# A change to a kernel

A Trainium2 kernel in raw Bass. Each change is traced through the code before it is run; then its result is given, and at the end why.

## The inputs

The reference program's inputs, by name, type and shape:

~~~text
x: float32 [1024, 512]
src: int32 [16384]
dst: int32 [16384]
L0_gnn_W: float32 [512, 512]
L0_gnn_b: float32 [512]
L0_mix_W_in: float32 [512, 512]
L0_mix_b_in: float32 [512]
L0_mix_Wq: float32 [64, 32]
L0_mix_Wk: float32 [64, 32]
L0_mix_Wv: float32 [64, 64]
L0_mix_W_out: float32 [512, 512]
L0_mix_b_out: float32 [512]
L0_ffn_gate_w: float32 [512, 16]
L0_ffn_w1: float32 [16, 512, 256]
L0_ffn_b1: float32 [16, 256]
L0_ffn_w2: float32 [16, 256, 512]
L0_ffn_b2: float32 [16, 512]
L0_ffn_sw1: float32 [512, 256]
L0_ffn_sb1: float32 [256]
L0_ffn_sw2: float32 [256, 512]
L0_ffn_sb2: float32 [512]
L1_gnn_wc: float32 [512, 512]
L1_gnn_wn: float32 [512, 512]
L1_gnn_bias: float32 [512]
L1_mix_w_qkv: float32 [512, 1536]
L1_mix_w_proj: float32 [512, 512]
L1_mix_b_proj: float32 [512]
L1_ffn_Wg: float32 [512, 64]
L1_ffn_bg: float32 [64]
L1_ffn_W1: float32 [64, 512, 256]
L1_ffn_b1: float32 [64, 256]
L1_ffn_W2: float32 [64, 256, 512]
L1_ffn_b2: float32 [64, 512]
L1_ffn_gamma: float32 [512]
L1_ffn_beta: float32 [512]
~~~

## The kernel

This version passes the check below. Parts that the changes do not touch are left out, as marked.

~~~python
from contextlib import ExitStack
import concourse.bass as bass
from concourse import mybir
ALU = mybir.AluOpType
ACT = mybir.ActivationFunctionType
AX_X = mybir.AxisListType.X
F32 = mybir.dt.float32
F32R = mybir.dt.float32r
F16 = mybir.dt.float16
BF16 = mybir.dt.bfloat16
I32 = mybir.dt.int32
U32 = mybir.dt.uint32
RMAX = bass.bass_isa.ReduceOp.max
ds = bass.ds
P = 128
N = 1024
D = 512
NE = 16384
T = N // P
K = D // P
HEADS = 8
DH = D // HEADS
SLICE = 32
GRP = 4 * P
NG = NE // GRP
SHIFT = NG * T
HID = 256
HJ = HID // P
E0 = 16
CAP = N // E0
E1 = 64
C = 80
NC = -(-N // C)
U = 4
MAXT = E1 + (2 * N - E1) // C + U
MAXT -= MAXT % U
EPS = 1e-5
EXACT = 2048
def build(nc, A, out):
    with ExitStack() as ctx:
        def sb(name, shape, dt=F32):
            return ctx.enter_context(nc.sbuf_tensor(name, shape, dt))
        def rounded(name, shape):
            return nc.alloc_sbuf_tensor_at(name, shape, F32R, offset=-(-nc.sbuf_base // 32) * 32)
# ... lines 45 to 56 left out
        def S(name):
            name = name[:-1] if name[:-1] in adds else name
            if name not in sems:
                sems[name] = ctx.enter_context(nc.semaphore(name))
            return sems[name]
        def count(name, n):
            return S(name), n + (adds[name[:-1]] * int(name[-1]) if name[:-1] in adds else 0)
        toks = [nc.dram_tensor(f"tok{L}_scratch", (N, D), F32).ap() for L in range(2)]
        accs = [nc.dram_tensor(f"acc{b}_scratch", (N, D), F32).ap() for b in range(2)]
        chosen_d = nc.dram_tensor("chosen_scratch", (2 * N, D), F32).ap()
        X = sb("X", [P, T, D])
        XN = sb("XN", [P, T, D])
        XT = sb("XT", [P, K, N])
        H_lo = rounded("H_lo", [P, T, D])
        H = sb("H", [P, T, D])
        CT = sb("CT", [P, T, N])
        AT = rounded("AT", [P, T, N])
# ... lines 74 to 76 left out
        W = sb("W", [P, 4, K, D])
        BC = sb("BC", [P, 5, D])
        BG = sb("BG", [P, E1])
# ... lines 80 to 99 left out
        BDQ = sb("BDQ", [P, 2 * SLICE])
        BDK = sb("BDK", [P, 2 * SLICE])
        BDV = sb("BDV", [P, 2 * DH])
        GW = sb("GW", [P, K, E0 + E1])
# ... lines 104 to 110 left out
        most = sb("most", [P, 2])
# ... lines 112 to 119 left out
        KV = sb("KV", [P, D])
        PR = sb("PR", [P, T, E1])
# ... lines 122 to 141 left out
        PS = ctx.enter_context(nc.psum_tensor("PS", [P, 8, 512], F32))
# ... lines 143 to 155 left out
        XM = ATf[:, 0:4096].rearrange("p (c n) -> p c n", c=K)
        V = ATf[:, 4096:8192].rearrange("p (t n) -> p t n", t=T)
        Q = B1[:, :].rearrange("p (t n) -> p t n", t=T)
        OT = B1[:, :].rearrange("p (c n) -> p c n", c=K)
        KTr = XN[:, :, :].rearrange("p a b -> p (a b)").rearrange("p (c n) -> p c n", c=K)
        QT = KTr
        KR = H
        SHT = B1[:, 0:2048].rearrange("p (j n) -> p j n", j=HJ)
        PT = B1[0:E0, 2048:3072]
        PTW = B1[0:E0, 3072:4096]
        O1 = CTf[:, 0:512].rearrange("p (t e) -> p t e", t=T)
        O2 = CTf[:, 512:1024].rearrange("p (t e) -> p t e", t=T)
        MB = CTf[:, 1024:1280].bitcast(BF16).rearrange("p (t e) -> p t e", t=T)
        SWW = CTf[:, 1280:1792].rearrange("p (t e) -> p t e", t=T)
        SL = CTf[:, 1792:2304].rearrange("p (t e) -> p t e", t=T)
        SLT = CTf[:, 2304:2816].rearrange("p (t e) -> p t e", t=T)
        SWT = CTf[0:E1, 2816:3840]
# ... lines 173 to 176 left out
        EW = [ATf[:, u * 2048:(u + 1) * 2048] for u in range(U)]
        EW1 = [w[:, 0:1024].rearrange("p (k n) -> p k n", k=K) for w in EW]
        EW2 = [w[:, 1024:2048].rearrange("p (j n) -> p j n", j=HJ) for w in EW]
        def expert_space(f, n):
            g = [f[0:n, u * D:(u + 1) * D] for u in range(U)]
            at = U * D
            gt = [f[:, at + b * K * n:at + (b + 1) * K * n].rearrange("p (k n) -> p k n", k=K) for b in range(2)]
            at += 2 * K * n
            ht = [f[:, at + b * HJ * n:at + (b + 1) * HJ * n].rearrange("p (j n) -> p j n", j=HJ) for b in range(2)]
            return g, gt, ht
# ... lines 187 to 190 left out
        YG = [CTf[:, m * 2 * D:(m + 1) * 2 * D].rearrange("p (c n) -> p c n", c=2) for m in range(T)]
        rows = CTf[0:C, 7424:7424 + 3 * MAXT].rearrange("p (a e) -> p a e", e=MAXT)
        place_ge = Hf[:, 1024:1024 + 2 * T * NC].rearrange("p (a c) -> p a c", a=2 * T)
        RB = XT[:, :, :].rearrange("p a b -> p (a b)").rearrange("p (t n) -> p t n", t=T)
        lane_hot = Hf[:, 2048:4096].rearrange("p (a n) -> p a n", a=2 * T)[:, :, 0:C]
        tile_hot = CTf[:, 4096:4096 + 2 * T * MAXT].rearrange("p (a n) -> p a n", a=2 * T)
        def norm_banks(n):
            return (4, 5, 6) if n % 2 else (0, 1, 2, 3)
# ... lines 199 to 201 left out
        def _(sp):
            def rows2(dram, q):
                return dram.rearrange("(t p) d -> p t d", p=P)[:, 2 * q:2 * q + 2, :]
# ... lines 205 to 217 left out
            sp.dma_start(cols_sm[:, 192:196], A["L0_mix_b_in"].rearrange("(c p) -> p c", p=P),
                         allow_slow_non_contiguous=True).then_inc(S("bias_in"), 16)
            sp.dma_start(cols_sm[:, 196:198], A["L0_ffn_sb1"].rearrange("(c p) -> p c", p=P),
                         allow_slow_non_contiguous=True).then_inc(S("bias_in"), 16)
            sp.wait_ge(*count("bd_zero", 3))
            for h in range(2):
                r = slice(h * DH, (h + 1) * DH)
                sp.dma_start(BDQ[r, h * SLICE:(h + 1) * SLICE], A["L0_mix_Wq"]).then_inc(S("bd_in"), 16)
                sp.dma_start(BDK[r, h * SLICE:(h + 1) * SLICE], A["L0_mix_Wk"]).then_inc(S("bd_in"), 16)
                sp.dma_start(BDV[r, h * DH:(h + 1) * DH], A["L0_mix_Wv"]).then_inc(S("bd_in"), 16)
            sp.dma_start(W[:, 2], wv(A["L0_mix_W_out"])).then_inc(S("wout_in"), 16)
            sp.dma_start(GW[:, :, 0:E0], wv(A["L0_ffn_gate_w"])).then_inc(S("gate_in"), 16)
# ... lines 230 to 243 left out
            sp.wait_ge(*count("mix_ready0", T))
            sp.dma_start(W[:, 2], qkv[:, :, 2 * D:3 * D]).then_inc(S("wv_in"), 16)
            sp.wait_ge(*count("xn_ready1", T))
            sp.dma_start(toks[0].rearrange("(t p) d -> p t d", p=P), XN[:, :, :]).then_inc(S("tok_out"), 16)
            def load0(i, u):
                e = U * i + u
                sp.dma_start(EW1[u], A["L0_ffn_w1"][ds(e, 1)].rearrange("a (k p) n -> p (a k) n", p=P)
                             ).then_inc(S(f"ew{u}_in0"), 16)
                sp.dma_start(EW2[u], A["L0_ffn_w2"][ds(e, 1)].rearrange("a (k p) n -> p (a k) n", p=P)
                             ).then_inc(S(f"ew{u}_in0"), 16)
# ... lines 254 to 263 left out
            for q in range(T // 2):
                for b, dst in enumerate((X, XN)):
                    sp.dma_start(dst[:, 2 * q:2 * q + 2, :], rows2(accs[b], q)).then_inc(S(f"x_in{q}"), 16)
            sp.wait_ge(*count("shared_ready", T))
            sp.dma_start(W[:, 0], qkv[:, :, D:2 * D]).then_inc(S("wk_in"), 16)
            sp.wait_ge(*count("h_ready1", T))
# ... lines 270 to 276 left out
            sp.wait_ge(*count("xn_ready3", T))
            sp.dma_start(toks[1].rearrange("(t p) d -> p t d", p=P), XN[:, :, :]).then_inc(S("tok_out"), 16)
            sp.wait_ge(*count("table_ready", 3))
            turns = sp.value_load(trow_i[0:1, P:P + 1], min_val=3, max_val=MAXT // U)
            def load1(i, u):
                e = sp.value_load(trow_i[0:1, ds(U * i + u, 1)], min_val=0, max_val=E1 - 1)
                sp.dma_start(EW1[u], A["L1_ffn_W1"][ds(e, 1)].rearrange("a (k p) n -> p (a k) n", p=P)
                             ).then_inc(S(f"ew{u}_in1"), 16)
                sp.dma_start(EW2[u], A["L1_ffn_W2"][ds(e, 1)].rearrange("a (k p) n -> p (a k) n", p=P)
                             ).then_inc(S(f"ew{u}_in1"), 16)
# ... lines 287 to 303 left out
        def _(pool):
# ... lines 305 to 307 left out
            pool.memset(BDK[:, :], 0.0).then_inc(S("bd_zero"), 1)
            pool.memset(BDV[:, :], 0.0).then_inc(S("bd_zero"), 1)
            pool.memset(onescol[:, :], 1.0).then_inc(S("consts"), 1)
            pool.memset(ones_b[:, :], 1.0).then_inc(S("consts"), 1)
# ... lines 312 to 323 left out
            def bias(n, row):
                for m in range(T):
                    pool.wait_ge(*count(f"xn_ready{n}", m + 1))
                    pool.tensor_tensor(X[:, m, :], X[:, m, :], BC[:, row, :], ALU.add).then_inc(S(f"x_biased{n}"), 1)
            pool.wait_ge(*count("bias_in", 16 * 8))
            bias(0, 1)
            pool.tensor_tensor(BC[:, 3, :], BC[:, 3, :], BC[:, 4, :], ALU.add).then_inc(S("biases_added"), 1)
            for m in range(T):
                pool.wait_ge(*count("h_done0", m + 1))
                pool.tensor_tensor(H[:, m, :], H[:, m, :], BC[:, 0, :], ALU.add).then_inc(S("h_biased"), 1)
            pool.wait_ge(*count("most_part", 1))
            pool.partition_all_reduce(most[:, 1:2], most[:, 0:1], P, RMAX).then_inc(S("most_all"), 1)
            pool.wait_ge(*count("most_all", 1))
            pool.tensor_copy(most_i[:, :], most[0:1, 1:2]).then_inc(S("most_ready"), 1)
            bias(1, 2)
            def gather0(i, u):
                e = U * i + u
                pool.tensor_copy(icur[0:CAP, u:u + 1], ic0[:, ds(e, 1)]).then_inc(S("icur_set"), 1)
                pool.wait_ge(*count("icur_set", e + 1))
                pool.sem_inc(S("pool_passed"))
                pool.indirect_dma_start(G0[u], None, toks[0], bass.IndirectOffsetOnAxis(ap=icur[0:CAP, u:u + 1], axis=0)
                                        ).then_inc(S(f"g{u}_in0"), 16)
            def scatter0(i, u):
                e = U * i + u
                b = u % 2
                pool.wait_ge(*count(f"scattered{b}", 16 * (U // 2 * i + u // 2)))
                pool.tensor_copy(iout[0:CAP, u:u + 1], ic0[:, ds(e, 1)]).then_inc(S("iout_set"), 1)
                pool.wait_ge(*count("iout_set", e + 1))
                pool.wait_ge(*count("ey_done0", e + 1))
                pool.sem_inc(S("pool_passed"))
                pool.indirect_dma_start(accs[b], bass.IndirectOffsetOnAxis(ap=iout[0:CAP, u:u + 1], axis=0), Y0[b], None,
                                        compute_op=ALU.add).then_inc(S(f"scattered{b}"), 16)
            pool.wait_ge(*count("ic0_ready", 1))
            pool.wait_ge(*count("tok_out", 16))
            pool.wait_ge(*count("mix_ready0", T))
            for u in range(U):
# ... lines 360 to 367 left out
            for m in range(T):
                if m == 0:
                    pool.wait_ge(*count("ey_ready0", E0))
                pool.tensor_copy(AT[:, m, :], CT[:, m, :]).then_inc(S("counts_rounded"), 1)
            pool.wait_ge(*count("biases_added", 1))
            bias(2, 3)
            pool.wait_ge(*count("late_in", 48))
            bias(3, 1)
            def gather1(i, u, first=False):
                e = U * i + u
                if not first:
                    pool.wait_ge(*count(f"g{u}_in1", 16 * i))
                    pool.wait_ge(*count("eT_ready1", e + (1 - U)))
                pool.tensor_copy(icur[0:C, u:u + 1], rows_i[:, 0, ds(e, 1)]).then_inc(S("rows_set"), 1)
                pool.wait_ge(*count("rows_set", e + 1))
                pool.sem_inc(S("pool_passed"))
                pool.indirect_dma_start(G1[u], None, toks[1], bass.IndirectOffsetOnAxis(ap=icur[0:C, u:u + 1], axis=0),
                                        bounds_check=N - 1, oob_is_err=False).then_inc(S(f"g{u}_in1"), 16)
            def scatter1(i, u):
                e = U * i + u
                pool.wait_ge(*count(f"y1_out{u}", 16 * i))
                pool.tensor_copy(iout[0:C, u:u + 1], rows_i[:, 1, ds(e, 1)]).then_inc(S("outs_set"), 1)
                pool.wait_ge(*count("outs_set", e + 1))
                pool.wait_ge(*count("ey_done1", e + 1))
                pool.sem_inc(S("pool_passed"))
                pool.indirect_dma_start(chosen_d, bass.IndirectOffsetOnAxis(ap=iout[0:C, u:u + 1], axis=0), Y1[u], None,
                                        bounds_check=2 * N - 1, oob_is_err=False).then_inc(S(f"y1_out{u}"), 16)
            pool.wait_ge(*count("rows_ready", 1))
            pool.wait_ge(*count("table_ready", 3))
            pool.wait_ge(*count("tok_out", 32))
            turns = pool.value_load(trow_i[0:1, P:P + 1], min_val=3, max_val=MAXT // U)
            for u in range(U):
# ... lines 400 to 409 left out
        def _(act):
            def norm_root(n, m):
                act.wait_ge(*count(f"var_ready{n}", m + 1))
                act.activation(sd[:, m:m + 1], mv[:, m, 1:2], ACT.Sqrt, bias=epsc[:, 0:1]).then_inc(S(f"sd_ready{n}"), 1)
            def evict_xT(n, m):
                act.wait_ge(*count(f"xT_ready{n}", m + 1))
                act.activation(XT[:, :, m * P:(m + 1) * P],
                               PS[:, norm_banks(n)[m % len(norm_banks(n))], :].rearrange("p (k n) -> p k n", k=K), ACT.Copy
                               ).then_inc(S(f"xT_done{n}"), 1)
            def norm(n, lag):
                for m in range(T + lag):
                    if m < T:
                        norm_root(n, m)
                    if m >= lag:
                        evict_xT(n, m - lag)
            act.wait_ge(*count("consts", 8))
            for k in range(K):
                act.wait_ge(*count("wT_ready", k + 1))
                act.activation(W[:, 3, k, :], PS[:, 4 + k, :], ACT.Copy).then_inc(S("wT_done"), 1)
            norm(0, 1)
            act.wait_ge(*count("grow_ready", 1))
            def evict_h(m):
                act.wait_ge(*count("h_ready0", m + 1))
                act.activation(H[:, m, :], PS[:, 4 + m % 3, :], ACT.Copy).then_inc(S("h_done0"), 1)
            start = 0
            for m in range(T):
# ... lines 436 to 470 left out
            def exp_q(L):
                for t in range(T):
                    w = HEADS * (SLICE if L == 0 else DH)
                    act.wait_ge(*count(f"q_shifted{L}", t + 1))
                    act.activation(Q[:, t, 0:w], Q[:, t, 0:w], ACT.Exp).then_inc(S(f"q_exp{L}"), 1)
            def evict_v(L):
                for m in range(T):
                    act.wait_ge(*count(f"v_ready{L}", m + 1))
                    act.activation(V[:, m, :], PS[:, 4 + m % 4, :], ACT.Copy).then_inc(S(f"v_done{L}"), 1)
            def exp_k(L, g):
                act.wait_ge(*count(f"kmax_ready{L}", g + 1))
                act.activation(KTr[:, g, :], KTr[:, g, :], ACT.Exp, bias=kmax[:, g:g + 1],
                               accum_out=ksum[:, g:g + 1]).then_inc(S(f"k_exp{L}"), 1)
            def evict_kr(L):
                w = HEADS * (SLICE if L == 0 else DH)
                per = 512 // w
                for i in range(T // per):
                    act.wait_ge(*count(f"kr_ready{L}", i + 1))
                    for j in range(per):
                        ins = act.activation(KR[:, i * per + j, 0:w], PS[:, i % 4, j * w:(j + 1) * w], ACT.Copy)
                    ins.then_inc(S(f"kr_done{L}"), 1)
            def evict_qT(L):
                for i in range(2 * (2 if L == 0 else K)):
                    act.wait_ge(*count(f"qT_ready{L}", i + 1))
                    act.activation(QT[:, i // 2, (i % 2) * 512:(i % 2 + 1) * 512], PS[:, 4 + i % 4, :], ACT.Copy
                                   ).then_inc(S(f"qT_done{L}"), 1)
            def evict_oT(L):
                for i in range(2 * K):
                    act.wait_ge(*count(f"oT_ready{L}", i + 1))
                    act.activation(OT[:, i // 2, (i % 2) * 512:(i % 2 + 1) * 512], PS[:, 4 + i % 4, :], ACT.Copy
                                   ).then_inc(S(f"oT_done{L}"), 1)
            def softmax_exp(n):
                act.wait_ge(*count(f"logit_shifted{n}", 1))
                w = (E0, E1)[n]
                act.activation(PR[:, :, 0:w], PR[:, :, 0:w], ACT.Exp).then_inc(S(f"logit_exp{n}"), 1)
            act.wait_ge(*count("bias_in", 16 * 8))
            act.wait_ge(*count("gnn_ready0", T))
            for i in range(2 * K):
                act.wait_ge(*count("xm_ready", i + 1))
                act.activation(XM[:, i // 2, (i % 2) * 512:(i % 2 + 1) * 512], PS[:, 4 + i % 4, :], ACT.Identity,
                               bias=cols_sm[:, 192 + i // 2:193 + i // 2]).then_inc(S("xm_done"), 1)
            for i in range(4):
                act.wait_ge(*count("k_ready0", i + 1))
                act.activation(KTr[:, i // 2, (i % 2) * 512:(i % 2 + 1) * 512], PS[:, i % 4, :], ACT.Copy
                               ).then_inc(S("k_done0"), 1)
            evict_v(0)
            for g in range(2):
                exp_k(0, g)
            exp_q(0)
            evict_kr(0)
            evict_qT(0)
            evict_oT(0)
            norm(1, 3)
            softmax_exp(0)
            for i in range(2 * HJ):
                act.wait_ge(*count("sh_ready", i + 1))
                act.activation(SHT[:, i // 2, (i % 2) * 512:(i % 2 + 1) * 512], PS[:, 4 + i % 4, :],
                               ACT.Gelu_apprx_tanh, bias=cols_sm[:, 196 + i // 2:197 + i // 2]
                               ).then_inc(S("sh_done"), 1)
            def expert(L, i, u, first):
                e = U * i + u
                n, gt, ht = (CAP, GT0, HT0) if L == 0 else (C, GT1, HT1)
                b = u % 2
                act.wait_ge(*count(f"eT_ready{L}", e + 1))
                if not (first and u < 2):
                    act.wait_ge(*count(f"eh_ready{L}", e - 1))
                act.activation(gt[b].rearrange("p k n -> p (k n)"), PS[:, b, 0:K * n], ACT.Copy
                               ).then_inc(S(f"eT_done{L}"), 1)
                act.wait_ge(*count(f"eh_ready{L}", e + 1))
                if not (first and u < 2):
                    act.wait_ge(*count(f"ey_ready{L}", e - 1))
                if L == 1:
                    x = act.value_load(trow_i[0:1, ds(e, 1)], min_val=0, max_val=E1 - 1)
                    bias = [cols_sm[:, ds(x + (32 + j * E1), 1)] for j in range(HJ)]
                else:
                    bias = [cols_sm[:, ds(e + j * E0, 1)] for j in range(HJ)]
                for j in range(HJ):
                    ins = act.activation(ht[b][:, j, :], PS[:, 2 + b, j * n:(j + 1) * n],
                                         ACT.Gelu_apprx_tanh if L == 0 else ACT.Relu, bias=bias[j])
                ins.then_inc(S(f"eh_done{L}"), 1)
            for u in range(U):
                expert(0, 0, u, True)
            with act.Fori(1, E0 // U) as i:
                for u in range(U):
                    expert(0, i, u, False)
            norm(2, 1)
            for m in range(T):
                act.wait_ge(*count("h_ready1", m + 1))
                act.activation(H_hi[:, m, :], PS[:, 4 + m % 4, :], ACT.Copy).then_inc(S("h1_rounded"), 1)
            for i in range(2 * K):
                act.wait_ge(*count("k_low", i + 1))
                k = KTr[:, i // 2, (i % 2) * 512:(i % 2 + 1) * 512]
                act.activation(k, k, ACT.Exp).then_inc(S("k_elu"), 1)
            evict_v(1)
            for g in range(K):
                exp_k(1, g)
            exp_q(1)
            evict_kr(1)
            evict_qT(1)
            evict_oT(1)
            norm(3, 3)
            softmax_exp(1)
            act.wait_ge(*count("swT_ready", 1))
            for h in range(2):
                act.activation(SWT[:, h * 512:(h + 1) * 512], PS[0:E1, 4 + h, :], ACT.Copy).then_inc(S("swT_done"), 1)
            for m in range(T):
                act.wait_ge(*count("rb_ready1", m + 1))
                act.activation(RB[:, m, :], PS[:, 4 + m % 4, :], ACT.Copy).then_inc(S("rb_done1"), 1)
            act.wait_ge(*count("table_ready", 3))
            turns = act.value_load(trow_i[0:1, P:P + 1], min_val=3, max_val=MAXT // U)
            for u in range(U):
                expert(1, 0, u, True)
            with act.Fori(1, turns) as i:
                for u in range(U):
# ... lines 585 to 588 left out
        def _(pe):
            def tr(bank, c0, in_, w=P):
                rows = in_.shape[0]
                return pe.transpose(PS[0:w, bank, c0:c0 + rows], in_, ident[0:rows, 0:rows])
            def transposes(n, m):
                banks = norm_banks(n)
                pe.wait_ge(*count(f"xn_ready{n}", m + 1))
                if m >= len(banks):
                    pe.wait_ge(*count(f"xT_done{n}", m + 1 - len(banks)))
                bank = banks[m % len(banks)]
                for k in range(K):
                    ins = tr(bank, k * P, XN[:, m, k * P:(k + 1) * P])
                ins.then_inc(S(f"xT_ready{n}"), 1)
            def token_rows(name, base, pairs, done, width=D, norm=None):
                def logits(m):
                    w, at = ((E0, 0), (E1, E0))[norm // 2]
                    pe.wait_ge(*count(f"xT_done{norm}", m + 1))
                    for k in range(K):
                        ins = pe.matmul(PS[:, 7, m * w:(m + 1) * w], XT[:, k, m * P:(m + 1) * P],
                                        GW[:, k, at:at + w], start=(k == 0), stop=(k == K - 1), skip_group_check=True)
                    if m == T - 1:
                        ins.then_inc(S(f"logit_ready{norm // 2}"), 1)
                if norm:
                    pe.wait_ge(*count("gate_in", 48))
                for m in range(T):
                    if m >= 4:
                        pe.wait_ge(*count(done, m - 3))
                    for n, (left, right) in enumerate(pairs):
                        ins = pe.matmul(PS[:, base + m % 4, 0:width], left[:, m * P:(m + 1) * P], right,
                                        start=(n == 0), stop=(n == len(pairs) - 1))
                    ins.then_inc(S(name), 1)
                    if norm and m >= 3:
                        transposes(norm, m - 3)
                    if norm and m >= 4:
                        logits(m - 4)
                if norm:
                    for m in range(T - 3, T):
                        transposes(norm, m)
                        logits(m - 1)
                    logits(T - 1)
# ... lines 629 to 650 left out
            def degree_parts(k):
                pe.wait_ge(*count("ct_done", 2 * (k + 1)))
                pe.wait_ge(*count("at_done", k + 1))
                for m in range(T):
                    pe.matmul(PS[:, 7, k * T + m:k * T + m + 1], AT[:, k, m * P:(m + 1) * P].bitcast(F32),
                              onescol[:, :], start=True, stop=True, skip_group_check=True)
                    ins = pe.matmul(PS[:, 7, T * T + k * T + m:T * T + k * T + m + 1], CT[:, k, m * P:(m + 1) * P],
                                    onescol[:, :], start=True, stop=True, skip_group_check=True)
                ins.then_inc(S("deg_ready"), 1)
            start = 0
            for m in range(T):
# ... lines 662 to 677 left out
                pe.matmul(banks[0], zero_b[:, 0:P], zero_b, start=False, stop=True)
                pe.matmul(banks[1], zero_b[:, 0:P], zero_b, start=False, stop=True).then_inc(S("ct_ready"), 1)
                if m >= 3:
                    pe.wait_ge(*count("h_done0", m - 2))
# ... lines 682 to 702 left out
            for i in range(2 * K):
# ... lines 704 to 707 left out
                for k in range(K):
                    ins = pe.matmul(PS[:, 4 + i % 4, :], W[:, 1, k, (i // 2) * P:(i // 2 + 1) * P],
                                    XT[:, k, (i % 2) * 512:(i % 2 + 1) * 512], start=(k == 0), stop=(k == K - 1))
                ins.then_inc(S("xm_ready"), 1)
            pe.wait_ge(*count("xm_done", 2 * K))
            pe.wait_ge(*count("bd_in", 16 * 6))
            for i in range(4):
                g, half = i // 2, i % 2
                for s in range(2):
                    ins = pe.matmul(PS[s * 64:(s + 1) * 64, i % 4, :], BDK[:, :],
                                    XM[:, 2 * g + s, half * 512:(half + 1) * 512], start=True, stop=True,
                                    skip_group_check=True)
                ins.then_inc(S("k_ready0"), 1)
            for m in range(T):
                if m >= 4:
                    pe.wait_ge(*count("v_done0", m - 3))
                for c in range(K):
                    ins = pe.matmul(PS[:, 4 + m % 4, c * P:(c + 1) * P], XM[:, c, m * P:(m + 1) * P], BDV[:, :],
                                    start=True, stop=True, skip_group_check=True)
                ins.then_inc(S("v_ready0"), 1)
            for m in range(T):
                if m == 0:
                    pe.wait_ge(*count("k_done0", 4))
                if m >= 4:
                    pe.wait_ge(*count("q_done0", m - 3))
                for c in range(K):
                    ins = pe.matmul(PS[:, m % 4, c * 64:(c + 1) * 64], XM[:, c, m * P:(m + 1) * P], BDQ[:, :],
                                    start=True, stop=True, skip_group_check=True)
                ins.then_inc(S("q_ready0"), 1)
            def attend(L):
                groups = 2 if L == 0 else K
                w = groups * P
                per = 512 // w
                pe.wait_ge(*count(f"k_exp{L}", groups))
                pe.wait_ge(*count(f"q_done{L}", T))
                for i in range(T // per):
                    if i >= 4:
                        pe.wait_ge(*count(f"kr_done{L}", i - 3))
                    for j in range(per):
                        for g in range(groups):
                            ins = tr(i % 4, j * w + g * P, KTr[:, g, (i * per + j) * P:(i * per + j + 1) * P])
                    ins.then_inc(S(f"kr_ready{L}"), 1)
                pe.wait_ge(*count(f"kr_done{L}", T // per))
                pe.wait_ge(*count(f"v_done{L}", T))
                for i in range(2 * groups):
                    g, half = i // 2, i % 2
                    pe.wait_ge(*count(f"q_soft{L}", 4 * (half + 1)))
                    if i >= 4:
                        pe.wait_ge(*count(f"qT_done{L}", i - 3))
                    for j in range(4):
                        ins = tr(4 + i % 4, j * P, Q[:, 4 * half + j, g * P:(g + 1) * P])
                    ins.then_inc(S(f"qT_ready{L}"), 1)
                vw = D // groups
                for g in range(groups):
                    for m in range(T):
                        ins = pe.matmul(PS[:, g, 0:vw], KR[:, m, g * P:(g + 1) * P],
                                        V[:, m, g * vw:(g + 1) * vw], start=(m == 0), stop=(m == T - 1))
                    ins.then_inc(S(f"kv_ready{L}"), 1)
                pe.wait_ge(*count(f"kv_done{L}", groups))
                pe.wait_ge(*count(f"qT_done{L}", 2 * groups))
                for i in range(2 * K):
                    c, half = i // 2, i % 2
                    if i >= 4:
                        pe.wait_ge(*count(f"oT_done{L}", i - 3))
                    g, at = (c // 2, (c % 2) * P) if L == 0 else (c, 0)
                    pe.matmul(PS[:, 4 + i % 4, :], KV[:, g * vw + at:g * vw + at + P], QT[:, g, half * 512:(half + 1) * 512],
                              start=True, stop=True).then_inc(S(f"oT_ready{L}"), 1)
                pe.wait_ge(*count(f"oT_done{L}", 2 * K))
            attend(0)
# ... lines 777 to 796 left out
            for m in range(T):
                if m >= 4:
                    pe.wait_ge(*count("shared_done", m - 3))
                for j in range(HJ):
                    ins = pe.matmul(PS[:, 4 + m % 4, :], SHT[:, j, m * P:(m + 1) * P], W[:, 0, 2 + j, :],
                                    start=(j == 0), stop=(j == HJ - 1))
                ins.then_inc(S("shared_ready"), 1)
            pe.wait_ge(*count("top_ready", 2))
            tr(0, 0, ixf0[:, :], CAP)
            tr(0, E0, sc0[:, :], CAP).then_inc(S("scT_ready"), 1)
            pe.wait_ge(*count("shared_done", T))
            for m in range(T):
                if m >= 4:
# ... lines 810 to 814 left out
            def expert_T(L, e, u, i):
                n, g = (CAP, G0) if L == 0 else (C, G1)
                pe.wait_ge(*count(f"g{u}_in{L}", (i + 1) * 16))
                pe.sem_inc(S("pe_passed"))
                for k in range(K):
                    ins = tr(u % 2, k * n, g[u][:, k * P:(k + 1) * P])
                ins.then_inc(S(f"eT_ready{L}"), 1)
            def expert_h(L, e, u, i):
                n, gt = (CAP, GT0) if L == 0 else (C, GT1)
                b = u % 2
                pe.wait_ge(*count(f"eT_done{L}", e + 1))
                pe.wait_ge(*count(f"ew{u}_in{L}", (i + 1) * 32))
                for j in range(HJ):
                    for k in range(K):
                        ins = pe.matmul(PS[:, 2 + b, j * n:(j + 1) * n], EW1[u][:, k, j * P:(j + 1) * P], gt[b][:, k, :],
                                        start=(k == 0), stop=(k == K - 1), skip_group_check=True)
                ins.then_inc(S(f"eh_ready{L}"), 1)
            def expert(L, i, u, first=False, last=False):
                e = U * i + u
                n, ht = (CAP, HT0) if L == 0 else (C, HT1)
                b = u % 2
                if not (last and u == U - 1):
                    expert_h(L, e + 1, (u + 1) % U, i + (u + 1) // U)
                if not (last and u >= U - 2):
                    expert_T(L, e + 2, (u + 2) % U, i + (u + 2) // U)
                pe.wait_ge(*count(f"eh_done{L}", e + 1))
                if not (first and u < 2):
                    pe.wait_ge(*count(f"ey_done{L}", e - 1))
                for j in range(HJ):
                    ins = pe.matmul(PS[0:n, 4 + b, :], ht[b][:, j, :], EW2[u][:, j, :],
                                    start=(j == 0), stop=(j == HJ - 1))
                ins.then_inc(S(f"ey_ready{L}"), 1)
            def experts_begin(L):
                expert_T(L, 0, 0, 0)
                expert_h(L, 0, 0, 0)
                expert_T(L, 1, 1, 0)
# ... lines 851 to 862 left out
            pe.wait_ge(*count("wn_in", 16))
            token_rows("h_ready1", 4, [(XT[:, k], W[:, 3, k, :]) for k in range(K)], "h_done1")
            pe.wait_ge(*count("h_done1", T))
            pe.wait_ge(*count("counts_rounded", T))
            pe.wait_ge(*count("most_ready", 1))
            most = pe.value_load(most_i[0:1, 0:1], min_val=0, max_val=NE)
            with pe.If(most <= EXACT):
                token_rows("gnn_ready1", 0, [(AT[:, k], h[:, k, :]) for k in range(T) for h in (H_hi, H_lo)],
                           "gnn_done1")
            with pe.If(most > EXACT):
                token_rows("gnn_ready1", 0, [(CT[:, k], h[:, k, :].bitcast(F32)) for k in range(T)
                                             for h in (H_hi, H_lo)], "gnn_done1")
            pe.wait_ge(*count("gnn_done1", T))
            pe.wait_ge(*count("wk_in", 16))
            for i in range(2 * K):
                c, half = i // 2, i % 2
                if i >= 4:
                    pe.wait_ge(*count("k_done1", i - 3))
                for k in range(K):
                    ins = pe.matmul(PS[:, i % 4, :], W[:, 0, k, c * P:(c + 1) * P],
                                    XT[:, k, half * 512:(half + 1) * 512], start=(k == 0), stop=(k == K - 1))
                ins.then_inc(S("k_ready1"), 1)
            pe.wait_ge(*count("wv_in", 16))
            token_rows("v_ready1", 4, [(XT[:, k], W[:, 2, k, :]) for k in range(K)], "v_done1")
            pe.wait_ge(*count("k_done1", 2 * K))
            pe.wait_ge(*count("wq_in", 16))
            token_rows("q_ready1", 0, [(XT[:, k], W[:, 1, k, :]) for k in range(K)], "q_done1")
            pe.wait_ge(*count("v_done1", T))
            attend(1)
            pe.wait_ge(*count("wc_in", 16))
            pe.wait_ge(*count("proj_in", 16))
            token_rows("mix_ready1", 0, [(XT[:, k], W[:, 3, k, :]) for k in range(K)]
                       + [(OT[:, c], W[:, 1, c, :]) for c in range(K)], "mix_done1", norm=3)
            pe.wait_ge(*count("mix_done1", T))
            pe.wait_ge(*count("xT_done3", T))
            pe.wait_ge(*count("mb_ready", 1))
            for m in range(T):
                for q in range(m + 1):
                    pe.matmul(PS[:, 1, m * E1:(m + 1) * E1], tri_b[:, :] if q == m else ones_b[:, :], MB[:, q, :],
                              start=(q == 0), stop=(q == m), skip_group_check=True)
            for q in range(T):
                ins = pe.matmul(PS[:, 2, 0:E1], ones_b[:, :], MB[:, q, :], start=(q == 0), stop=(q == T - 1))
# ... lines 905 to 936 left out
        def _(dve):
            own = [0]
            def step(ins):
                ins.then_inc(S("dve_step"), 1)
                own[0] += 1
            def settle():
                dve.wait_ge(*count("dve_step", own[0]))
            def stats(n, m, src):
                step(dve.bn_stats(st[:, m, :], src[:, m, :]))
                settle()
                dve.bn_aggr(mv[:, m, :], st[:, m, :]).then_inc(S(f"var_ready{n}"), 1)
            def inverse_root(n, m):
                dve.wait_ge(*count(f"sd_ready{n}", m + 1))
                step(dve.reciprocal(rs[:, m:m + 1], sd[:, m:m + 1]))
                settle()
            def norm(n, before):
                for m in range(T + 1):
                    if m < T:
                        before(m)
                        stats(n, m, X)
                    if m >= 1:
                        inverse_root(n, m - 1)
                        dve.tensor_scalar(XN[:, m - 1, :], X[:, m - 1, :], mv[:, m - 1, 0:1], rs[:, m - 1:m],
                                          ALU.subtract, ALU.mult).then_inc(S(f"xn_ready{n}"), 1)
            def input_tile(m):
                if m % 2 == 0:
                    dve.wait_ge(*count(f"x_in{m // 2}", 16))
            def add_mix(L, m):
                dve.wait_ge(*count(f"mix_ready{L}", m + 1))
                dve.tensor_tensor(X[:, m, :], X[:, m, :], PS[:, m % 4, :], ALU.add).then_inc(S(f"mix_done{L}"), 1)
                dve.wait_ge(*count(f"mix_done{L}", m + 1))
            def add_routed(m):
                if m % 2 == 0:
                    dve.wait_ge(*count(f"x_in{m // 2}", 48))
                step(dve.tensor_tensor(X[:, m, :], X[:, m, :], XN[:, m, :], ALU.add))
                settle()
# ... lines 973 to 1021 left out
            def adjacency(m):
                dve.wait_ge(*count("ct_done", 2 * (m + 1)))
                step(dve.tensor_scalar(AT[:, m, :], CT[:, m, :], 1.0, None, ALU.min))
                settle()
                dve.tensor_tensor(AT[:, m, m * P:(m + 1) * P], AT[:, m, m * P:(m + 1) * P].bitcast(F32), ident[:, :],
                                  ALU.max).then_inc(S("at_done"), 1)
            start = 0
            for m in range(T):
# ... lines 1030 to 1048 left out
            dve.wait_ge(*count("deg_ready", T))
            parts = PS[:, 7, 0:2 * T * T].rearrange("p (s k m) -> p s m k", s=2, k=T)
            step(dve.tensor_reduce(deg[:, :].rearrange("p (s m) -> p s m", s=2), parts, AX_X, ALU.add))
            settle()
            dve.tensor_scalar(deg[:, 0:T], deg[:, 0:T], 1e-30, None, ALU.max).then_inc(S("deg_done"), 1)
            step(dve.reciprocal(rcnt[:, :], deg[:, T:2 * T]))
            dve.wait_ge(*count("degroot_ready", 1))
            dve.reciprocal(dinv[:, :], sd[:, :]).then_inc(S("dinv_ready"), 1)
            dve.wait_ge(*count("dinv_ready", 1))
            step(dve.tensor_reduce(most[:, 0:1], CT[:, :, :].rearrange("p a b -> p (a b)"), AX_X, ALU.max))
            settle()
            dve.engine_nop().then_inc(S("most_part"), 1)
            for m in range(T):
                dve.wait_ge(*count("h_rounded", m + 1))
                dve.scalar_tensor_tensor(H_lo[:, m, :], H[:, m, :], dinv[:, m:m + 1], H_hi[:, m, :].bitcast(F32),
                                         ALU.mult, ALU.subtract).then_inc(S("h_split"), 1)
            for m in range(T):
                dve.wait_ge(*count("gnn_ready0", m + 1))
                dve.wait_ge(*count("x_biased0", m + 1))
                dve.scalar_tensor_tensor(X[:, m, :], PS[:, 4 + m % 4, :], dinv[:, m:m + 1], X[:, m, :],
                                         ALU.mult, ALU.add).then_inc(S("gnn_done0"), 1)
            def key_max(L, g):
                step(dve.tensor_reduce(kmax[:, g:g + 1], KTr[:, g, :], AX_X, ALU.max, negate=True))
                settle()
                dve.engine_nop().then_inc(S(f"kmax_ready{L}"), 1)
            def q_rows(L):
                w = SLICE if L == 0 else DH
                for m in range(T):
                    dve.wait_ge(*count(f"q_ready{L}", m + 1))
                    ps = PS[:, m % 4, 0:HEADS * w].rearrange("p (h s) -> p h s", h=HEADS)
                    q = Q[:, m, 0:HEADS * w].rearrange("p (h s) -> p h s", h=HEADS)
                    step(dve.tensor_reduce(qm[:, m, :], ps, AX_X, ALU.max))
                    settle()
                    dve.tensor_tensor(q, ps, qm[:, m, :].unsqueeze(2).to_broadcast([P, HEADS, w]), ALU.subtract
                                      ).then_inc(S(f"q_shifted{L}"), 1)
                    dve.wait_ge(*count(f"q_shifted{L}", m + 1))
                    dve.engine_nop().then_inc(S(f"q_done{L}"), 1)
            def q_soft(L):
                w = SLICE if L == 0 else DH
                for m in range(T):
                    q = Q[:, m, 0:HEADS * w].rearrange("p (h s) -> p h s", h=HEADS)
                    dve.wait_ge(*count(f"q_exp{L}", m + 1))
                    step(dve.tensor_reduce(qs[:, m, :], q, AX_X, ALU.add))
                    settle()
                    step(dve.reciprocal(qr[:, m, :], qs[:, m, :]))
                    settle()
                    dve.tensor_tensor(q, q, qr[:, m, :].unsqueeze(2).to_broadcast([P, HEADS, w]), ALU.mult
                                      ).then_inc(S(f"q_soft{L}"), 1)
# ... lines 1097 to 1120 left out
            def router_softmax(n):
# ... lines 1122 to 1125 left out
                if n == 1:
                    step(dve.tensor_tensor(pr, ps, BG[:, :].unsqueeze(1).to_broadcast([P, T, w]), ALU.add))
                    settle()
                    ps = pr
                step(dve.tensor_reduce(pm[:, :], ps, AX_X, ALU.max))
                settle()
                dve.tensor_tensor(pr, ps, pm[:, :].unsqueeze(2).to_broadcast([P, T, w]), ALU.subtract
                                  ).then_inc(S(f"logit_shifted{n}"), 1)
                dve.wait_ge(*count(f"logit_exp{n}", 1))
                step(dve.tensor_reduce(psm[:, :], pr, AX_X, ALU.add))
                settle()
                step(dve.reciprocal(pr_[:, :], psm[:, :]))
# ... lines 1138 to 1145 left out
            settle()
            for r in range(CAP // 8):
                s8 = sc0[:, r * 8:(r + 1) * 8]
                step(dve.max(s8, PTW))
                settle()
                step(dve.max_index(ix0[:, r * 8:(r + 1) * 8], s8, PTW))
                settle()
                step(dve.match_replace(PTW, s8, PTW, -1.0))
                settle()
                m = r
                dve.wait_ge(*count("x_biased1", m + 1))
                dve.wait_ge(*count("shared_ready", m + 1))
                dve.tensor_tensor(X[:, m, :], X[:, m, :], PS[:, 4 + m % 4, :], ALU.add).then_inc(S("shared_done"), 1)
            step(dve.tensor_scalar(PTW, PTW, 0.0, None, ALU.is_lt))
            dve.tensor_copy(ixf0[:, :], ix0[:, :]).then_inc(S("top_ready"), 1)
            settle()
            dve.tensor_tensor(PTW, PTW, PT, ALU.mult).then_inc(S("top_ready"), 1)
            dve.wait_ge(*count("scT_ready", 1))
            step(dve.tensor_copy(scT[:, :], PS[0:CAP, 0, 0:2 * E0]))
            settle()
            dve.tensor_copy(ic0[:, :], scT[:, 0:E0]).then_inc(S("ic0_ready"), 1)
            dve.engine_nop().then_inc(S("scT_done"), 1)
            dve.wait_ge(*count("shared_done", T))
            for m in range(T):
                dve.wait_ge(*count("rb_ready0", m + 1))
                dve.tensor_tensor(X[:, m, :], X[:, m, :], PS[:, 4 + m % 4, :], ALU.add).then_inc(S("rb_done0"), 1)
            def expert_out(L, i, u, first):
                e = U * i + u
                dve.wait_ge(*count(f"ey_ready{L}", e + 1))
                if L == 0:
                    if not (first and u < 2):
                        dve.wait_ge(*count(f"scattered{u % 2}", 16 * (U // 2 * i + u // 2)))
                    dve.tensor_scalar(Y0[u % 2], PS[0:CAP, 4 + u % 2, :], scT[:, ds(e + E0, 1)], None, ALU.mult
                                      ).then_inc(S("ey_done0"), 1)
                else:
                    if not first:
                        dve.wait_ge(*count(f"y1_out{u}", 16 * i))
                    dve.tensor_copy(Y1[u], PS[0:C, 4 + u % 2, :]).then_inc(S("ey_done1"), 1)
            for u in range(U):
                expert_out(0, 0, u, True)
            with dve.Fori(1, E0 // U) as i:
                for u in range(U):
# ... lines 1188 to 1199 left out
            for i in range(2 * K):
# ... lines 1201 to 1203 left out
                dve.wait_ge(*count("k_elu", i + 1))
                dve.scalar_tensor_tensor(k, PS[:, i % 4, :], 0.0, k, ALU.max, ALU.add).then_inc(S("k_done1"), 1)
            dve.wait_ge(*count("k_done1", 2 * K))
            for g in range(K):
# ... lines 1208 to 1250 left out
            settle()
            dve.tensor_reduce(ecol[:, :], cntb[:, 0, :], AX_X, ALU.add).then_inc(S("ecol_ready"), 1)
            step(dve.tensor_scalar(trow[:, P:P + 1], cntb[0:1, 2, E1 - 1:E1], float(U - 1), None, ALU.add))
            settle()
# ... lines 1255 to 1283 left out
            settle()
            dve.engine_nop().then_inc(S("hot_ready"), 1)
            dve.wait_ge(*count("erow_ready", 1))
            step(dve.tensor_scalar(trow[:, 0:P], PS[0:1, 3, 0:P], float(E1 - 1), None, ALU.min))
# ... lines 1288 to 1299 left out
            dve.tensor_copy(rows_i[:, 1, :], rows[:, 1, :]).then_inc(S("outs_ready"), 1)
            dve.wait_ge(*count("tok_out", 32))
            for m in range(T):
                dve.wait_ge(*count("rb_done1", m + 1))
# ... lines 1304 to 1311 left out
            def result(m):
                inverse_root(4, m)
                dve.scalar_tensor_tensor(X[:, m, :], XN[:, m, :], rs[:, m:m + 1], X[:, m, :], ALU.mult, ALU.add
                                         ).then_inc(S("out_ready"), 1)
# ... lines 1316 to 1329 left out
_INS = ['x', 'src', 'dst', 'L0_gnn_W', 'L0_gnn_b', 'L0_mix_W_in', 'L0_mix_b_in', 'L0_mix_Wq', 'L0_mix_Wk',
# ... lines 1331 to 1334 left out
def kernel(**inputs):
# ... lines 1336 to 1341 left out
    for name in _INS:
        a = _np.ascontiguousarray(inputs[name])
        arrays[f"in_{name}_dram"] = a
        aps[name] = nc.dram_tensor(f"in_{name}_dram", a.shape, _mybir.dt.from_np(a.dtype), kind="ExternalInput").ap()
    out = nc.dram_tensor("out_0_dram", (N, D), _mybir.dt.float32, kind="ExternalOutput").ap()
# ... lines 1347 to 1350 left out
~~~

## The check

Each version is built for the chip and then run in the instruction-level simulator with its race detector on. The run must end, and the outputs must be finite and agree with the reference within bounds. A version can fail by a data race, a semaphore race, a deadlock, NaN or inf, wrong values, a read of memory that it has not written, or a refusal by the build. The simulator fills memory that was never written with NaN and refuses most reads of bytes that still belong to an earlier tile. The race detector takes semaphore waits and drains, with what follows from them, as order. Queue order serves between TensorE's matmuls and transposes, except in the row-tile case below; on another engine it does not order a compute instruction's write after an earlier compute instruction's read, whatever the distance. It also counts as data races, when nothing orders them, two engines on one PSUM bank and 32-partition quadrant, reads included; two matmuls from different row tiles of one tiling mode into one bank and quadrant; and two Pool instructions in which different Q7 cores both read or both write the same 16 partitions, the cores being counted from each operand's start partition. A wait on an engine's compute instruction covers its earlier compute instructions. Most reads of SBUF or PSUM bytes last written under another tensor's name are refused, padding included.

## Change 1, to the kernel above

~~~diff
--- before.py
+++ after.py
@@ -336,6 +336,9 @@
             pool.wait_ge(*count("most_all", 1))
             pool.tensor_copy(most_i[:, :], most[0:1, 1:2]).then_inc(S("most_ready"), 1)
             bias(1, 2)
+            for m in range(T):
+                pool.wait_ge(*count("shared_done", m + 1))
+                pool.tensor_tensor(X[:, m, :], X[:, m, :], XN[:, m, :], ALU.add).then_inc(S("shared_added"), 1)
             def gather0(i, u):
                 e = U * i + u
                 pool.tensor_copy(icur[0:CAP, u:u + 1], ic0[:, ds(e, 1)]).then_inc(S("icur_set"), 1)
@@ -513,10 +516,10 @@
                 act.wait_ge(*count("k_ready0", i + 1))
                 act.activation(KTr[:, i // 2, (i % 2) * 512:(i % 2 + 1) * 512], PS[:, i % 4, :], ACT.Copy
                                ).then_inc(S("k_done0"), 1)
-            evict_v(0)
             for g in range(2):
                 exp_k(0, g)
             exp_q(0)
+            evict_v(0)
             evict_kr(0)
             evict_qT(0)
             evict_oT(0)
@@ -527,6 +530,10 @@
                 act.activation(SHT[:, i // 2, (i % 2) * 512:(i % 2 + 1) * 512], PS[:, 4 + i % 4, :],
                                ACT.Gelu_apprx_tanh, bias=cols_sm[:, 196 + i // 2:197 + i // 2]
                                ).then_inc(S("sh_done"), 1)
+            act.wait_ge(*count("tok_out", 16))
+            for m in range(T):
+                act.wait_ge(*count("shared_ready", m + 1))
+                act.activation(XN[:, m, :], PS[:, 4 + m % 4, :], ACT.Copy).then_inc(S("shared_done"), 1)
             def expert(L, i, u, first):
                 e = U * i + u
                 n, gt, ht = (CAP, GT0, HT0) if L == 0 else (C, GT1, HT1)
@@ -561,10 +568,10 @@
                 act.wait_ge(*count("k_low", i + 1))
                 k = KTr[:, i // 2, (i % 2) * 512:(i % 2 + 1) * 512]
                 act.activation(k, k, ACT.Exp).then_inc(S("k_elu"), 1)
-            evict_v(1)
             for g in range(K):
                 exp_k(1, g)
             exp_q(1)
+            evict_v(1)
             evict_kr(1)
             evict_qT(1)
             evict_oT(1)
@@ -719,13 +726,6 @@
                                     skip_group_check=True)
                 ins.then_inc(S("k_ready0"), 1)
             for m in range(T):
-                if m >= 4:
-                    pe.wait_ge(*count("v_done0", m - 3))
-                for c in range(K):
-                    ins = pe.matmul(PS[:, 4 + m % 4, c * P:(c + 1) * P], XM[:, c, m * P:(m + 1) * P], BDV[:, :],
-                                    start=True, stop=True, skip_group_check=True)
-                ins.then_inc(S("v_ready0"), 1)
-            for m in range(T):
                 if m == 0:
                     pe.wait_ge(*count("k_done0", 4))
                 if m >= 4:
@@ -734,6 +734,13 @@
                     ins = pe.matmul(PS[:, m % 4, c * 64:(c + 1) * 64], XM[:, c, m * P:(m + 1) * P], BDQ[:, :],
                                     start=True, stop=True, skip_group_check=True)
                 ins.then_inc(S("q_ready0"), 1)
+            for m in range(T):
+                if m >= 4:
+                    pe.wait_ge(*count("v_done0", m - 3))
+                for c in range(K):
+                    ins = pe.matmul(PS[:, 4 + m % 4, c * P:(c + 1) * P], XM[:, c, m * P:(m + 1) * P], BDV[:, :],
+                                    start=True, stop=True, skip_group_check=True)
+                ins.then_inc(S("v_ready0"), 1)
             def attend(L):
                 groups = 2 if L == 0 else K
                 w = groups * P
@@ -882,12 +889,11 @@
                     ins = pe.matmul(PS[:, i % 4, :], W[:, 0, k, c * P:(c + 1) * P],
                                     XT[:, k, half * 512:(half + 1) * 512], start=(k == 0), stop=(k == K - 1))
                 ins.then_inc(S("k_ready1"), 1)
-            pe.wait_ge(*count("wv_in", 16))
-            token_rows("v_ready1", 4, [(XT[:, k], W[:, 2, k, :]) for k in range(K)], "v_done1")
             pe.wait_ge(*count("k_done1", 2 * K))
             pe.wait_ge(*count("wq_in", 16))
             token_rows("q_ready1", 0, [(XT[:, k], W[:, 1, k, :]) for k in range(K)], "q_done1")
-            pe.wait_ge(*count("v_done1", T))
+            pe.wait_ge(*count("wv_in", 16))
+            token_rows("v_ready1", 4, [(XT[:, k], W[:, 2, k, :]) for k in range(K)], "v_done1")
             attend(1)
             pe.wait_ge(*count("wc_in", 16))
             pe.wait_ge(*count("proj_in", 16))
@@ -1055,9 +1061,6 @@
             dve.wait_ge(*count("degroot_ready", 1))
             dve.reciprocal(dinv[:, :], sd[:, :]).then_inc(S("dinv_ready"), 1)
             dve.wait_ge(*count("dinv_ready", 1))
-            step(dve.tensor_reduce(most[:, 0:1], CT[:, :, :].rearrange("p a b -> p (a b)"), AX_X, ALU.max))
-            settle()
-            dve.engine_nop().then_inc(S("most_part"), 1)
             for m in range(T):
                 dve.wait_ge(*count("h_rounded", m + 1))
                 dve.scalar_tensor_tensor(H_lo[:, m, :], H[:, m, :], dinv[:, m:m + 1], H_hi[:, m, :].bitcast(F32),
@@ -1067,6 +1070,9 @@
                 dve.wait_ge(*count("x_biased0", m + 1))
                 dve.scalar_tensor_tensor(X[:, m, :], PS[:, 4 + m % 4, :], dinv[:, m:m + 1], X[:, m, :],
                                          ALU.mult, ALU.add).then_inc(S("gnn_done0"), 1)
+            step(dve.tensor_reduce(most[:, 0:1], CT[:, :, :].rearrange("p a b -> p (a b)"), AX_X, ALU.max))
+            settle()
+            dve.engine_nop().then_inc(S("most_part"), 1)
             def key_max(L, g):
                 step(dve.tensor_reduce(kmax[:, g:g + 1], KTr[:, g, :], AX_X, ALU.max, negate=True))
                 settle()
@@ -1152,10 +1158,6 @@
                 settle()
                 step(dve.match_replace(PTW, s8, PTW, -1.0))
                 settle()
-                m = r
-                dve.wait_ge(*count("x_biased1", m + 1))
-                dve.wait_ge(*count("shared_ready", m + 1))
-                dve.tensor_tensor(X[:, m, :], X[:, m, :], PS[:, 4 + m % 4, :], ALU.add).then_inc(S("shared_done"), 1)
             step(dve.tensor_scalar(PTW, PTW, 0.0, None, ALU.is_lt))
             dve.tensor_copy(ixf0[:, :], ix0[:, :]).then_inc(S("top_ready"), 1)
             settle()
@@ -1165,7 +1167,7 @@
             settle()
             dve.tensor_copy(ic0[:, :], scT[:, 0:E0]).then_inc(S("ic0_ready"), 1)
             dve.engine_nop().then_inc(S("scT_done"), 1)
-            dve.wait_ge(*count("shared_done", T))
+            dve.wait_ge(*count("shared_added", T))
             for m in range(T):
                 dve.wait_ge(*count("rb_ready0", m + 1))
                 dve.tensor_tensor(X[:, m, :], X[:, m, :], PS[:, 4 + m % 4, :], ALU.add).then_inc(S("rb_done0"), 1)
~~~

### Trace

1. The hunks, in order.
 - Pool: after `bias(1, 2)`, eight adds `X[:, m, :] += XN[:, m, :]`, each after `shared_done` m+1, incrementing the new semaphore `shared_added`.
 - ScalarE: `evict_v(0)` moves behind `exp_k` and `exp_q(0)` (PSUM banks 4 to 7, V).
 - ScalarE: a wait on `tok_out` 16, then eight copies of PSUM bank 4+m%4 into `XN[:, m, :]`, incrementing `shared_done`.
 - ScalarE: `evict_v(1)` moves in the same way.
 - TensorE, layer 0: the V loop moves behind the Q loop.
 - TensorE, layer 1: V moves behind Q, and the wait on `v_done1` T before `attend(1)` goes.
 - VectorE: the reduction of CT into `most`, with its settle and `most_part`, moves behind the `gnn_done0` loop.
 - VectorE: the shared add in the top-k loop goes, together with its waits on `x_biased1` and `shared_ready`.
 - VectorE: the wait on `shared_done` T becomes one on `shared_added` T.

2. Pool operands. Both inputs and the output are F32 in SBUF, start at partition 0 and span 128 partitions. Each Q7 core therefore stays on its own 16 partitions. GpSimd touches no PSUM here, because ScalarE does the evacuation, so the operands are legal.

3. Who writes XN before Pool reads it? ScalarE writes `XN[:, m, :]` and its copy carries `shared_done`. Pool waits for `shared_done` m+1 = 1 at m=0, 5 at m=4 and 8 at m=7. Each read is of the tile just written, under the name XN.

4. Does ScalarE overwrite XN while it is still being read? The readers of the layer-0 normalised rows are TensorE's `transposes(1, m)` and the `toks[0]` store. ScalarE's own `norm(1, 3)` waits for `xT_ready1` up to 8, which covers the transposes. `act.wait_ge(*count("tok_out", 16))` covers the store, and that store follows `xn_ready1` T, which covers VectorE's writes. The KTr/QT aliases were last used in `attend(0)`, before that norm. The XN overwrite is ordered.

5. PSUM banks 4 to 7 for the shared rows. TensorE writes bank 4 at m=0 and again at m=4, the latter after `shared_done` 1, which is now ScalarE's read of that bank. At m=7 it waits for 4, the read of bank 7. Before the `rb` writes it waits for `shared_done` T. VectorE no longer reads these banks here, so each bank has one reader, ordered both ways.

6. Could the new ScalarE copies deadlock? Their needs are `tok_out` 16 (SP, after `xn_ready1` T) and `shared_ready` (TensorE, after SHT, which ScalarE finished just above). TensorE's printed wait on `top_ready` comes after the shared loop. VectorE's top-k no longer waits on the shared rows. Pool reaches its new waits after `most_part` and `xn_ready1`, neither of which needs Pool to be further on. No cycle appears in the printed lines.

7. Now the X tile itself, with Pool's neighbours. `bias(1, 2)` issues `pool.tensor_tensor(X[:, m, :], X[:, m, :], BC[:, row, :], ALU.add).then_inc(S(f"x_biased{n}"), 1)` for m = 0 to 7. The new loop then reads and writes the same `X[:, m, :]`, also on Pool. What orders the second access after the first? Pool's only wait in the new loop is `shared_done` m+1. There is no Pool wait on `x_biased1`.

8. Does `shared_done` imply `x_biased1` indirectly? Going backwards for m=0: ScalarE's copy waits `shared_ready` 1 and `tok_out` 16. `tok_out` follows `xn_ready1` T, VectorE's normalisation, which is the input of the bias loop and not its result. `shared_ready` follows TensorE's matmuls on SHT, which follow ScalarE's Gelu, XT and W. None of these consumes the biased X. The one printed consumer of `x_biased1` was VectorE's `dve.wait_ge(*count("x_biased1", m + 1))`, and this change deletes it. Later Pool increments such as `icur_set` come after the adds, so a wait on them cannot order the adds behind the biases. Lines 777 to 796 (TensorE) and 1097 to 1120 (VectorE) are left out; nothing printed puts such a wait there.

9. Does queue order on Pool serve instead? By the check it does so between TensorE's matmuls and transposes, except in the row-tile case; on another engine it does not order a compute instruction's write after an earlier compute instruction's read, whatever the distance. Bias m=0 reads and writes `X[:, 0, :]`; the add m=0 writes it eight Pool instructions later. The Trainium skill states that a Pool instruction's completion gates only what waits on its semaphore and does not hold back the next Pool instruction. On silicon each core handles its own partitions, so the value would probably be right, but the detector's order is missing. The kernel itself waits for Pool to Pool dependences elsewhere: `most_all` before the copy into `most_i`, and `biases_added` before `bias(2, 3)`. The finding: an unordered pair on X, for each m, on every schedule.

10. The later X users. VectorE waits for `shared_added` T = 8 before the `rb_done0` adds, and that wait on Pool covers Pool's earlier instructions too. So VectorE's access is ordered; only the Pool pair stays open.

11. The later XN reload, `dst[:, 2 * q:2 * q + 2, :]` from `accs`, sits behind lines left out on SP. In the printed lines, VectorE's `rb_done0` follows `shared_added`, and the Pool scatters follow the adds in Pool's queue and wait on expert outputs that VectorE issues after `shared_added`. No fresh suspicion remains on a printed line.

12. Layer 0, V after Q. TensorE's Q loop needs `k_done0` 4 and, from m=4, `q_done0` 1 to 4 from VectorE. ScalarE passes `exp_k` and `exp_q(0)` without V. TensorE then issues V; at m=4 it waits for `v_done0` 1, and ScalarE reaches `evict_v(0)` once `q_shifted0` is 8, which TensorE's earlier Q loop feeds. Banks 4 to 7 were released by `xm_done` 2K. `attend(0)` still waits `v_done0` T before its transposes into banks 4 to 7.

13. Layer 1. Q uses banks 0 to 3 after `k_done1` 2K; V uses banks 4 to 7, whose last printed user was `h_ready1`, closed by `h_done1` T. The dropped wait on `v_done1` T is repeated inside `attend(1)`, before qT and before V is read. The transposes ahead of that wait use banks 0 to 3, guarded by `q_done1` T. This closes.

14. The moved reduction. CT's readers and `most[:, 0:1]` are unchanged, `settle()` still precedes `most_part`, and Pool's `partition_all_reduce` waits for it. Pool sits there only after `bias(0, 1)`, which VectorE's `gnn_done0` loop needs through `x_biased0`, and after its H adds, so there is no cycle.

15. Weighing up. The stepped V and Q order, the XN reuse and the new bank reader all close. What does not close is Pool's `X[:, m, :]` add after its own bias on the same tile with no wait on `x_biased1`, certain on every schedule if the left-out lines hold no such order. The forecast is a data race on X, reported between two Pool instructions.

Verdict before the run: it fails with a data race (chance of passing: 14 in 100).

### Result

The version failed with a data race.

~~~text
RaceCondition: Single-core race (core 0)
READ(X) without proper synchronization with prior op WRITE(X) which is Pool instruction #44, but this READ is only synchronized with Pool instructions through #41.
Prior Instruction I-436 :  PL TensorTensor wait:S[xn_ready]>=9 out=[dt.float32@X_set:[[4096, 128], [1, 512]]] in=[dt.float32@X_set:[[4096, 128], [1, 512]], dt.float32@BC_set+1024:[[2560, 128], [1, 512]]] op=AluOpType.add  update:S[x_biased]++1
Current Instruction I-452 :  PL TensorTensor wait:S[shared_done]>=1 out=[dt.float32@X_set:[[4096, 128], [1, 512]]] in=[dt.float32@X_set:[[4096, 128], [1, 512]], dt.float32@XN_set:[[4096, 128], [1, 512]]] op=AluOpType.add  update:S[shared_added]++1
~~~

## Trying a fix

Step 7 found it. Instruction #44, I-436, is `bias(1, 2)` at m=0 (`xn_ready` >= 9), writing X; I-452 is the new add, waiting only `shared_done` >= 1, with Pool ordered through #41. The add needs a wait on `x_biased1` m+1.

~~~diff
--- before.py
+++ after.py
@@ -338,4 +338,5 @@
             bias(1, 2)
             for m in range(T):
+                pool.wait_ge(*count("x_biased1", m + 1))
                 pool.wait_ge(*count("shared_done", m + 1))
                 pool.tensor_tensor(X[:, m, :], X[:, m, :], XN[:, m, :], ALU.add).then_inc(S("shared_added"), 1)
~~~

Each add now waits for the bias result of its own tile, so its read and write of X both follow the earlier write. The awaited increments are already ahead in Pool's queue and need nothing from the adds, so no deadlock arises. `shared_added` T still orders VectorE behind Pool. The remaining risk is a second fault behind this first message, in the XN reuse or the moved V loops, likely only through left-out lines. Chance of passing: 87 in 100.

The patched version passed the check.

The run confirms that the wait on `x_biased1` m+1 closes the reported race, with no deadlock and no second fault in the simulator; the patched version was not run on a chip. It cures the fault and adds no more order than needed, because each add waits only for its own tile's bias. Every part of the change is kept, and no other printed place needs the same wait. The moved loops passed only together, so no run tested one hunk alone.

## Why change 1 failed

The rule comes from the check: outside TensorE, queue order does not stand in for a wait or an explicit drain between one compute instruction's write and a later compute instruction's read of one tile, or between such a read and a later write. In the passing kernel VectorE made the shared add, behind its own wait on `x_biased1`. The change deleted that wait together with the add, and the add that it placed on Pool did not carry it along.

Chip: both adds start at partition 0, so the same Q7 core handles the same partitions in both. The stale reads that the Trainium skill, in its GPSIMD reference, warns of are reads of partitions that a different core wrote. Harm on a chip is unsettled, not run.

The trace in hindsight. The forecast was right. Steps 7 and 8 decided it. Step 9 quotes the rule on a write after an earlier read and speaks of the add's write, whereas the message flags the add's READ after the bias's WRITE; that is incomplete, the pair being the same. Steps 8 and 11 rested partly on left-out lines. The message settles step 8's doubt, and the pass of the patched version bears out, for the simulator, step 11 and the reordering in steps 12 to 14.

To carry over. When an in-place add moves to the engine that already wrote the tile, check that the wait on the earlier write's semaphore moves with it, unless another wait or an explicit drain already orders the two: on Pool, queue order did not satisfy the race detector here.
